# A change to a kernel

A Trainium2 kernel in raw Bass. Each change is traced through the code before it is run; then its result is given, and at the end why.

## The inputs

The reference program's inputs, by name, type and shape:

~~~text
x: float32 [4, 256, 256]
ctx_512: float32 [4, 256, 64]
g_xattn: float32 [1]
g_ffn: float32 [1]
L0_xattn_W0: float32 [8, 64, 32]
L0_xattn_a_self0: float32 [8, 32]
L0_xattn_a_neigh0: float32 [8, 32]
L0_xattn_b0: float32 [8, 32]
L0_xattn_W1: float32 [8, 256, 32]
L0_xattn_a_self1: float32 [8, 32]
L0_xattn_a_neigh1: float32 [8, 32]
L0_xattn_b1: float32 [8, 32]
L0_ffn_w_router: float32 [8, 256]
L0_ffn_wg: float32 [8, 640, 256]
L0_ffn_wu: float32 [8, 640, 256]
L0_ffn_wd: float32 [8, 256, 640]
L0_ffn_sg: float32 [2, 640, 256]
L0_ffn_su: float32 [2, 640, 256]
L0_ffn_sd: float32 [2, 256, 640]
~~~

## The kernel

This version passes the check below. Parts that the changes do not touch are left out, as marked.

~~~python
import itertools
from contextlib import ExitStack
import concourse.bass as bass
from concourse import mybir
F32 = mybir.dt.float32
BF16 = mybir.dt.bfloat16
U32 = mybir.dt.uint32
I32 = mybir.dt.int32
ALU = mybir.AluOpType
ACT = mybir.ActivationFunctionType
AX = mybir.AxisListType
P = 128
B, N, D = 4, 256, 256
F_IN = 64
HEADS, FO = 8, 32
E, NSH, I = 8, 2, 640
T = B * N
HV = N // P
TT = T // P
KC = D // P
IC = I // P
TOPK = 2
SLOT_TILES = TOPK * TT + E - 1
REGION = T + P
REGIONS = E + 1
ROW = D + 8
W_COL, ID_COL = D, D + 1
QUAD = 4
UNITS = HV * HEADS // QUAD
LAYERS = 2
LEAK = 0.2
MASK = 1e10
EPS = 1e-5
BIG = 3.0e38
GU = 2 * I
W_GU, W_DOWN = KC * GU, IC * D
W_EXP = W_GU + W_DOWN
SHARED_AT = E * W_EXP
SHARED_DOWN_AT = SHARED_AT + NSH * W_GU
GATE_CHUNKS = ((0, 256), (256, 256), (512, 128))
SIDES = 2
KINDS = 2
T_ROWS = KINDS * HEADS
T_AT, S_AT, WA_COLS = 0, T_ROWS, T_ROWS + HEADS
A_COLS = SIDES * HEADS
RAMPS = 17
PIECES = NSH * IC
DOWNS = ((0, 0), (0, 1), (1, 0), (1, 1))
FILL_ORDER = (0, 1, 2, 3, 4, 5, 6, PIECES, 7, 8, 9, PIECES + 1, PIECES + 2, PIECES + 3)
SLOTS_IN = 6
RING = 3
WEIGHTS_AHEAD = 2
PEELED = 4
ROUTED_LOOPS = (SLOT_TILES - WEIGHTS_AHEAD - PEELED) // SLOTS_IN
QUADS = HEADS // QUAD
ORDER = ((0, 0), (1, 0), (2, 0), (0, 1), (3, 0), (1, 1), (2, 1), (3, 1))
STREAM = len(ORDER)
ALL_UNITS = STREAM * UNITS
LAST = STREAM - 1
PAIR = 2
AHEAD = 4
def second_layer(L):
    return 0 <= L < STREAM and ORDER[L][1] == 1
def step_after(n, steps):
    return UNITS * (ORDER.index((n, 1)) + 1) + steps
TURN_X_NORM = {step_after(n, UNITS): n for n in range(PAIR)}
COPY_X_NORM = {step_after(n, UNITS + 1): n for n in range(PAIR)}
CHOOSE = {step_after(n, UNITS + 2 + k): (n, k) for n in range(PAIR) for k in range(2)}
PLACE_FIRST = step_after(0, 2 * UNITS + 1)
def routers_before(w):
    return sum(1 for at in COPY_X_NORM if at < w)
def layer_of(n, layer):
    return ORDER.index((n, layer))
def nodes_at(L):
    ready = UNITS * (L - 2) + 1
    if ORDER[L][1] == 1:
        ready = max(ready, UNITS * (layer_of(ORDER[L][0], 0) + 1) + 2)
    return ready
NODES_AT = {nodes_at(L): L for L in range(PAIR, STREAM)}
FIRST_FILL = step_after(0, UNITS + 1)
SECOND_FILL = step_after(1, UNITS + 1)
def filler_slots(w):
    if w < FIRST_FILL:
        return ()
    if w < SECOND_FILL:
        first = 2 * (w - FIRST_FILL) - 1
        return tuple((0, FILL_ORDER[s]) if 0 <= s < len(FILL_ORDER) else None for s in (first, first + 1))
    first = 2 * (w - SECOND_FILL) - 1
    return tuple((1, s) if s >= 0 else None for s in (first, first + 1))
FILLED = 2 * (ALL_UNITS - SECOND_FILL) - 1
def piece_bank(n, i):
    return (PIECES * (n - 1) + i) % 3 if n > 0 else i % 2
def gate_col(i):
    c0, cw = GATE_CHUNKS[i * P // 256]
    return 2 * c0 + i * P - c0, 2 * c0 + cw + i * P - c0
def build(nc, x, ctx_t, w0, w1, w0_t, w1_t, a_cols, gates, bias_t, w_router, w_routed, w_shared, t_rows, slots, out):
    with ExitStack() as stack:
        def sb(name, shape, dt=F32):
            return stack.enter_context(nc.sbuf_tensor(name, shape, dt))[(slice(None),) * len(shape)]
        def bank(name, shape, dt=F32):
            return stack.enter_context(nc.psum_tensor(name, shape, dt))[(slice(None),) * len(shape)]
        def sem(name):
            return stack.enter_context(nc.semaphore(name))
# ... lines 104 to 106 left out
        x_norm_t = [sb(f"x_norm_t{c}", [P, KC, N]) for c in range(PAIR)]
# ... lines 108 to 110 left out
        tanh_gates = sb("tanh_gates", [P, 2])
# ... lines 112 to 121 left out
        LATE = 7
# ... lines 123 to 137 left out
        x_in = [carve([P, HV, D]) if n < PAIR else sb(f"x_in{n}", [P, HV, D]) for n in range(B)]
        spare_in = tile_in.rearrange("p s r -> p (s r)")
        spare_t = tile_t.rearrange("p s k n -> p (s k n)")
        mask = [carve([P, HV, D]) for n in range(PAIR)] + [
            spare_in[:, n * HV * D:(n + 1) * HV * D].rearrange("p (h d) -> p h d", h=HV) for n in range(B - PAIR)]
        ctx_sb = [carve([P, N]) for c in range(PAIR)]
# ... lines 144 to 146 left out
        a_sb = carve([P, LAYERS * KC, A_COLS])
        gates_sb = carve([P, 2])
        t_wide = [carve([P, QUADS * KINDS, QUAD * N]) for c in range(PAIR)]
# ... lines 150 to 159 left out
        stats = [carve([P, HV, 8]) for c in range(PAIR)]
# ... lines 161 to 165 left out
        rows = [[carve([P, HV, ROW]) for k in range(TOPK)] for n in range(PAIR)] + late_rows
        def bias_col(kind, layer, quad):
            a = layer * QUADS + quad
            return bias[:, kind, a:a + 1]
        ps_c = bank("ps_c", [P, 2, 512])
# ... lines 171 to 174 left out
        ps_o = bank("ps_o", [P, 512])
        ps_n = bank("ps_n", [P, 512])
        ps_chunk = (ps_c[:, 0, :], ps_c[:, 1, :], ps_n)
        ps_wide = (ps_c.rearrange("p a n -> p (a n)"), ps_pt)
        ld_w0, ld_w1, ld_router = sem("ld_w0"), sem("ld_w1"), sem("ld_router")
        ld_w0_t, ld_w1_t, ld_a, ld_gates = sem("ld_w0_t"), sem("ld_w1_t"), sem("ld_a"), sem("ld_gates")
        ld_x = [sem(f"ld_x{n}") for n in range(B)]
        ld_ctx = [sem(f"ld_ctx{c}") for c in range(PAIR)]
        ld_shared = sem("ld_shared")
        ld_expert = [sem(f"ld_expert{e}") for e in range(E)]
        ring_filled = sem("ring_filled")
        const_step, ident_ready = sem("const_step"), sem("ident_ready")
        ramp_ready = sem("ramp_ready")
        wide_ready, wide_copied = sem("wide_ready"), sem("wide_copied")
        nodes_ready, t_copied, s_copied = sem("nodes_ready"), sem("t_copied"), sem("s_copied")
        st_t = sem("st_t")
        ld_t = [[sem(f"ld_t{c}{quad}") for quad in range(QUADS)] for c in range(PAIR)]
        pads_ready, st_pads = sem("pads_ready"), sem("st_pads")
        gates_ready, wa_summed, wa_ready = sem("gates_ready"), sem("wa_summed"), sem("wa_ready")
        dstep, bn_ready, var_ready, inv_ready, mask_ready = sem("dstep"), sem("bn_ready"), sem("var_ready"), sem("inv_ready"), sem("mask_ready")
        mask_step, moment_step, squares_ready, var_step = sem("mask_step"), sem("moment_step"), sem("squares_ready"), sem("var_step")
        pool_passed = sem("pool_passed")
        feat_ready, feat_copied = sem("feat_ready"), sem("feat_copied")
        bent_ready, max_ready = sem("bent_ready"), sem("max_ready")
# ... lines 199 to 222 left out
        before = sb("before", [P, HV * E])
# ... lines 224 to 246 left out
        @block.sync
        def _(sp):
            def load_ctx(n):
                sp.dma_start(ctx_sb[n % PAIR][0:F_IN, :], ctx_t[n]).then_inc(ld_ctx[n % PAIR], 16)
            def load_x(n):
                sp.dma_start(x_in[n], x[n * N:(n + 1) * N, :].rearrange("(h p) d -> p h d", p=P)).then_inc(ld_x[n], 16)
            sp.dma_start(a_sb, a_cols.rearrange("(c p) a -> p c a", p=P)).then_inc(ld_a, 16)
            load_x(0)
            load_ctx(1)
            load_x(1)
            sp.dma_start(w0_sb[0:F_IN, :], w0).then_inc(ld_w0, 16)
            sp.dma_start(gates_sb, gates.rearrange("(o d) -> o d", o=1).to_broadcast([P, 2])).then_inc(ld_gates, 16)
            sp.dma_start(w1_t_sb, w1_t.rearrange("(k p) n -> p k n", p=P)).then_inc(ld_w1_t, 16)
            sp.dma_start(w1_sb, w1.rearrange("(k p) n -> p k n", p=P)).then_inc(ld_w1, 16)
# ... lines 261 to 264 left out
            def spread_rows(L):
                c = L % PAIR
                sp.wait_ge(t_copied, L)
                sp.dma_start(t_rows[L], t_few[c][0:T_ROWS, :]).then_inc(st_t, 16)
                if L >= PAIR:
                    sp.wait_ge(max_ready, UNITS * (L - 1))
                sp.wait_ge(st_t, 16 * L)
                for quad in range(QUADS):
                    half = KINDS * QUAD
                    src = t_rows[L, quad * half:(quad + 1) * half, :].rearrange("(o r) n -> o (r n)", o=1)
                    sp.dma_start(t_wide[c][:, quad * KINDS:(quad + 1) * KINDS, :].rearrange("p k n -> p (k n)"),
                                 src.to_broadcast([P, half * N])).then_inc(ld_t[c][quad], 16)
# ... lines 277 to 292 left out
            def load_tile(j, slot):
                row = sp.value_load(row_i[0:1, bass.ds(j, 1)], min_val=0, max_val=REGION * REGIONS - P)
                sp.dma_start(tile_in[:, slot, :], slots[bass.ds(row, P), :]).then_inc(r_ld[slot], 16)
# ... lines 296 to 306 left out
            FULL = SLOT_TILES // SLOTS_IN - 1
# ... lines 308 to 317 left out
        def _(pool):
# ... lines 319 to 328 left out
            for ramp, step, first, mult in ((ramp_pri, -1, E, 0), (ramp_128, P, 0, 0), (ramp_tile, 1, 0, 0),
                                            (ramp_region, REGION, 0, 0), (next_row, REGION, 0, 0), (token_id, P, 0, 1), (ramp_row, 0, 0, 1)):
                pool.iota(ramp, pattern=[[step, ramp.shape[1]]], base=first, channel_multiplier=mult,
                          allow_small_or_imprecise_dtypes=True).then_inc(ramp_ready, 1)
            pool.memset(zero_row, 0.0).then_inc(fill_step, 1)
            pool.memset(pad_row, 0.0).then_inc(fill_step, 1)
# ... lines 335 to 340 left out
            def power(nth, c):
                if 0 < nth < B:
                    pool.wait_ge(squares_ready, nth)
                    pool.tensor_scalar(stats[c][:, :, 7:8], stats[c][:, :, 7:8], 1.0 / D, EPS, ALU.mult, ALU.add).then_inc(var_step, 1)
                    pool.wait_ge(var_step, nth)
                else:
                    pool.wait_ge(var_ready, 1 if nth == 0 else nth - B + 2)
                pool.tensor_tensor(stats[c][:, :, 7:8], stats[c][:, :, 7:8], minus_half.rearrange("p (a o) -> p a o", o=1),
                                   ALU.pow).then_inc(inv_ready, 1)
            def copy_rows(n):
                pool.wait_ge(x_norm_ready, HV * n + HV)
                pool.sem_inc(pool_passed, 1)
                pool.tensor_copy(rows[n][1][:, :, 0:D], rows[n][0][:, :, 0:D]).then_inc(rows_copied, 1)
            def send_rows(n):
                pool.wait_ge(sent_ready, n + 1)
                pool.sem_inc(pool_passed, 1)
                for k in range(TOPK):
                    for half in range(HV):
                        pool.indirect_dma_start(
                            out=slots, out_offset=bass.IndirectOffsetOnAxis(ap=pos[:, n, k, half:half + 1], axis=0),
                            in_=rows[n][k][:, half, :], in_offset=None).then_inc(st_early_rows if n < PAIR else st_late_rows, 16)
            def make_mask(n, c):
                pool.wait_ge(inv_ready, n + 1)
                for half in range(HV):
                    pool.tensor_scalar(mask[n][:, half, :], x_in[n][:, half, :], stats[c][:, half, 6:7], stats[c][:, half, 7:8],
                                       ALU.subtract, ALU.mult).then_inc(mask_step, 1)
                pool.wait_ge(mask_step, HV * (n + 1))
                pool.tensor_scalar(mask[n], mask[n], 1.0, MASK, ALU.subtract, ALU.mult).then_inc(mask_ready, 1)
            for n in range(B):
                power(n, n % PAIR)
                make_mask(n, n % PAIR)
            for n in range(B):
                if n == 2:
                    send_rows(0)
                if n == 3:
                    send_rows(1)
                power(B + n, n % PAIR)
# ... lines 378 to 387 left out
            def add_tile(j, slot, y_slot):
                pool.wait_ge(r_ysb, j + 1)
                pool.sem_inc(pool_passed, 1)
                pool.indirect_dma_start(
                    out=out, out_offset=bass.IndirectOffsetOnAxis(ap=tile_in[:, slot, ID_COL:ID_COL + 1].bitcast(U32), axis=0),
                    in_=y_sb[:, y_slot, :], in_offset=None, compute_op=ALU.add).then_inc(r_add, 16)
                pool.wait_ge(r_add, 16 * (j + 1))
# ... lines 395 to 400 left out
        def _(pe):
            def feature_sources(L):
                n, layer = ORDER[L]
                if layer == 0:
                    v = ctx_sb[n % PAIR]
                    return [(v[0:F_IN, :], w0_sb[0:F_IN, :], wa_sb[0:F_IN, 0, :])]
                return [(h0_t[n][:, k, :], w1_sb[:, k, :], wa_sb[:, 1 + k, :]) for k in range(KC)]
            def sources_ready(L):
                n, layer = ORDER[L]
                if layer == 0:
                    pe.wait_ge(ld_ctx[n % PAIR], 16 * (n // PAIR + 1))
                else:
                    pe.wait_ge(wa_ready, 2)
                    pe.wait_ge(h0_ready, n + 1)
            def nodes(L):
# ... lines 416 to 428 left out
                mm.then_inc(nodes_ready, 1)
            def sum_columns(layer):
                rows_in = F_IN if layer == 0 else P
                for k in range(1 if layer == 0 else KC):
                    for c in range(KC):
                        lhs = w0_t_sb[:, c, :] if layer == 0 else w1_t_sb[:, c, k * P:(k + 1) * P]
                        mm = pe.matmul(ps_t[0:rows_in, k * A_COLS:(k + 1) * A_COLS], lhs, a_sb[:, layer * KC + c, :],
                                       start=(c == 0), stop=(c == KC - 1))
                mm.then_inc(wa_summed, 1)
            def first_wide(quad):
                v, w, wa = feature_sources(0)[0]
                for i in range(QUAD):
                    a = T_AT + quad * KINDS * QUAD + i
                    mm = pe.matmul(ps_wide[quad][:, i * N:(i + 1) * N], wa[:, a:a + 1].to_broadcast([F_IN, P]), v, start=True, stop=True)
                mm.then_inc(wide_ready, 1)
            def features(L):
                if ORDER[L][1] == 1:
# ... lines 446 to 454 left out
                                       start=(k == 0), stop=(k == len(src) - 1))
                mm.then_inc(feat_ready, 1)
            def turn(w):
                pe.wait_ge(probs_ready, w + 1)
                if w == 0:
                    pe.wait_ge(wide_copied, QUADS)
                else:
                    pe.wait_ge(probs_copied, w)
                for i in range(QUAD * HV):
                    mm = pe.transpose(ps_pt[:, i * P:(i + 1) * P], logits[:, w % AHEAD, i * P:(i + 1) * P], ident)
                mm.then_inc(probs_turned, 1)
            def weigh(w):
                L, u = w // UNITS, w % UNITS
# ... lines 468 to 482 left out
            def turn_rows(src, done):
                for half in range(HV):
                    for k in range(KC):
                        mm = pe.transpose(ps_t[:, (k * HV + half) * P:(k * HV + half + 1) * P],
                                          src[:, half, k * P:(k + 1) * P], ident)
                mm.then_inc(done, 1)
            def spread_inverse(L):
                pe.wait_ge(sums_inverted, L + 1)
                pe.wait_ge(feat_copied, min(L + 2, STREAM))
                if L > 0:
                    pe.wait_ge(invb_copied, L)
                for quad in range(QUADS):
                    for half in range(HV):
                        a = half * HEADS + quad * QUAD
                        v = inv_wide[:, a:a + QUAD, :].rearrange("p h f -> p (h f)")
                        mm = pe.transpose(ps_f[:, quad * N + half * P:quad * N + (half + 1) * P], v, ident)
                mm.then_inc(invb_turned, 1)
            def turn_h1(L):
                n = ORDER[L][0]
                pe.wait_ge(h1_ready, n + 1)
                for half in range(HV):
                    for quad in range(QUADS):
                        mm = pe.transpose(ps_t[:, half * D + quad * P:half * D + (quad + 1) * P],
                                          elu[L % PAIR][:, quad, half * P:(half + 1) * P], ident)
                mm.then_inc(h1_turned, 1)
            def turn_x_norm(n):
                pe.wait_ge(x_norm_ready, HV * (n + 1))
                turn_rows(rows[n][0], x_norm_turned)
            def router(n, dst):
                pe.wait_ge(x_norm_copied, n + 1)
                for half in range(HV):
                    for k in range(KC):
                        mm = pe.matmul(dst[:, half * E:(half + 1) * E], x_norm_t[n % PAIR][:, k, half * P:(half + 1) * P],
                                       router_w[:, k, :], start=(k == 0), stop=(k == KC - 1))
                mm.then_inc(router_ready, 1)
            def ranks(n, dst):
                pe.wait_ge(both_ready, n + 1)
                first, second = both_bf[:, 0:E], both_bf[:, E:2 * E]
                pe.matmul(dst[:, 0:E], below, first, start=True, stop=True)
                pe.matmul(dst[:, E:2 * E], below, second, start=True, stop=False)
                pe.matmul(dst[:, E:2 * E], ones_bf, first, start=False, stop=True)
                pe.matmul(dst[:, 2 * E:3 * E], ones_bf, first, start=True, stop=False)
                pe.matmul(dst[:, 2 * E:3 * E], ones_bf, second, start=False, stop=True).then_inc(ranks_ready, 1)
            def gate_up(n, i, dst):
                base = SHARED_AT + i // IC * W_GU
                for part, col in enumerate(gate_col(i % IC)):
                    for k in range(KC):
                        a = base + k * GU + col
                        mm = pe.matmul(dst[:, part * N:(part + 1) * N], weights[:, a:a + P],
                                       x_norm_t[n % PAIR][:, k, :], start=(k == 0), stop=(k == KC - 1))
                mm.then_inc(gu_ready, 1)
            def down(n, half, e, dst):
                for i in range(IC):
                    a = SHARED_DOWN_AT + e * W_DOWN + i * D
                    mm = pe.matmul(dst, hid_shared[:, e, i, half * P:(half + 1) * P], weights[:, a:a + D],
                                   start=(e == 0 and i == 0), stop=(e == NSH - 1 and i == IC - 1))
                if half == HV - 1 and e == NSH - 1:
                    mm.then_inc(y_ready, 1)
            def shared_piece(n, i):
                m = PIECES * (n - 1) + i
                if i == 0:
                    pe.wait_ge(x_norm_copied, n + 1)
                if m == 2:
                    pe.wait_ge(y_saved, 1)
                if m >= 3:
                    pe.wait_ge(hid_ready, PIECES * n + i - 2)
                gate_up(n, i, ps_chunk[piece_bank(n, i)])
            def filler(slot):
                n, piece = slot
                if n > 0:
                    shared_piece(n, piece)
                    return
                if piece == 0:
                    pe.wait_ge(ld_shared, 16)
                    pe.wait_ge(x_norm_copied, n + 1)
                if piece < PIECES:
                    if piece >= 2:
                        pe.wait_ge(hid_ready, PIECES * n + piece - 1)
                    gate_up(n, piece, ps_chunk[piece_bank(n, piece)])
                else:
                    half, e = DOWNS[piece - PIECES]
                    if piece == PIECES:
                        pe.wait_ge(t_copied, STREAM - 1)
                        pe.wait_ge(s_copied, STREAM)
                    pe.wait_ge(hid_ready, PIECES * n + IC * (e + 1))
                    down(n, half, e, ps_n[:, half * D:(half + 1) * D])
            pe.wait_ge(ident_ready, 1)
            pe.wait_ge(ld_a, 16)
            pe.wait_ge(ld_w0_t, 16)
            sum_columns(0)
            sources_ready(0)
            pe.wait_ge(wa_ready, 1)
            first_wide(0)
# ... lines 576 to 583 left out
            for w in range(ALL_UNITS):
# ... lines 585 to 603 left out
                if w == PLACE_FIRST:
                    ranks(0, ps_t)
                if slots_now and slots_now[1]:
                    filler(slots_now[1])
                if u == 3:
                    spread_inverse(L)
                if w in TURN_X_NORM:
                    pe.wait_ge(h1_read, TURN_X_NORM[w] + 1)
                    turn_x_norm(TURN_X_NORM[w])
            def shared_down(n, e, half):
                pe.wait_ge(hid_ready, PIECES * n + IC * (e + 1))
                if e == 0 and half == 0:
                    pe.wait_ge(probs_copied, ALL_UNITS)
                    if n > PAIR:
                        pe.wait_ge(y_saved, n - 1)
                down(n, half, e, ps_y[:, half, n % PAIR, :])
# ... lines 620 to 651 left out
            def turn_in(q, r):
                j = SLOTS_IN * q + r
                pe.wait_ge(r_ld[r % SLOTS_IN], 16 * (q + r // SLOTS_IN + 1))
                if not isinstance(j, int) or j >= 1:
                    pe.wait_ge(r_xtc, j)
                for k in range(KC):
                    mm = pe.transpose(ps_t[:, k * P:(k + 1) * P], tile_in[:, r % SLOTS_IN, k * P:(k + 1) * P], ident)
                mm.then_inc(r_xt, 1)
# ... lines 660 to 674 left out
            def down_at(q, r):
                e = pe.value_load(expert_i[0:1, bass.ds(SLOTS_IN * q + r, 1)], min_val=0, max_val=E - 1)
                return e * W_EXP
            def down_tile(q, r):
                j = SLOTS_IN * q + r
                off = down_at(q, r)
                pe.wait_ge(r_hid, 3 * j + 2)
                if not isinstance(j, int) or j >= 1:
                    pe.wait_ge(r_ysb, j)
                for i in range(IC):
                    if i == IC - 1:
                        pe.wait_ge(r_hid, 3 * j + 3)
                    mm = pe.matmul(ps_o[:, 0:D], hid_t[:, r % 2, i * P:(i + 1) * P],
                                   weights[:, bass.ds(off + (W_GU + i * D), D)], start=(i == 0), stop=(i == IC - 1))
                mm.then_inc(r_y, 1)
            def step(q, r):
                s = SLOTS_IN * q + r
                inner = not isinstance(s, int)
                if inner or s < SLOT_TILES:
                    gate_chunk(q, r, 0)
                if inner or s + 1 < SLOT_TILES:
                    turn_in(q, r + 1)
                if inner or s >= 1:
                    down_tile(q, r - 1)
                if inner or s < SLOT_TILES:
                    gate_chunk(q, r, 1)
                    gate_chunk(q, r, 2)
# ... lines 702 to 713 left out
                    step(q, r)
            for s in range(PEELED + SLOTS_IN * ROUTED_LOOPS, SLOT_TILES + 1):
                step(0, s)
        @block.scalar
        def _(act):
            act.dma_start(w0_t_sb, w0_t.rearrange("(k p) n -> p k n", p=P)).then_inc(ld_w0_t, 16)
            act.dma_start(ctx_sb[0][0:F_IN, :], ctx_t[0]).then_inc(ld_ctx[0], 16)
            act.wait_ge(ld_gates, 16)
            act.activation(tanh_gates, gates_sb, ACT.Tanh).then_inc(gates_ready, 1)
            def copy_features(L):
                act.wait_ge(feat_ready, L + 1)
                if L >= PAIR:
                    act.wait_ge(o_ready, L - PAIR + 1)
                act.activation(feat[L % PAIR].rearrange("p a d -> p (a d)"), ps_f, ACT.Copy).then_inc(feat_copied, 1)
            def mask_stats(n):
                c = n % PAIR
                act.wait_ge(ld_x[n], 16)
                if n >= PAIR:
                    act.wait_ge(mask_ready, n - PAIR + 1)
                for half in range(HV):
                    act.activation(hidden[:, half * D:(half + 1) * D], x_in[n][:, half, :], ACT.Copy,
                                   accum_out=stats[c][:, half, 4:5]).then_inc(moment_step, 1)
                act.wait_ge(moment_step, 2 * HV * (n - 1) + HV)
                act.activation(stats[c][:, :, 6:7], stats[c][:, :, 4:5], ACT.Copy, scale=1.0 / D).then_inc(moment_step, 1)
                act.activation(stats[c][:, :, 5:6], stats[c][:, :, 4:5], ACT.Copy, scale=-1.0 / D).then_inc(moment_step, 1)
                act.wait_ge(moment_step, 2 * HV * n)
                for half in range(HV):
                    ins = act.activation(hidden[:, half * D:(half + 1) * D], x_in[n][:, half, :], ACT.Square,
                                         bias=stats[c][:, half, 5:6], accum_out=stats[c][:, half, 7:8])
                ins.then_inc(squares_ready, 1)
            def copy_first_wide(quad):
                act.wait_ge(wide_ready, quad + 1)
                act.activation(t_wide[0][:, KINDS * quad, :], ps_wide[quad], ACT.Copy)
                act.activation(t_wide[0][:, KINDS * quad + 1, :], ps_wide[quad], ACT.Copy, scale=LEAK).then_inc(wide_copied, 1)
            def copy_nodes(L):
                act.wait_ge(nodes_ready, L + 1)
                if L >= PAIR:
                    act.wait_ge(max_ready, UNITS * (L - 1))
                act.activation(s_cols[L % PAIR].rearrange("p a h -> p (a h)"), ps_n[:, N:N + HV * HEADS], ACT.Copy).then_inc(s_copied, 1)
                if L > PAIR:
                    act.wait_ge(st_t, 16 * (L - PAIR))
                if L > 0:
                    act.activation(t_few[L % PAIR][0:T_ROWS, :], ps_n[0:T_ROWS, 0:N], ACT.Copy).then_inc(t_copied, 1)
            def exponent(w):
                L, u = w // UNITS, w % UNITS
                act.wait_ge(max_ready, w + 1)
                for i in range(QUAD):
                    v = logits[:, w % AHEAD, i * N:(i + 1) * N]
                    s = u * QUAD + i
                    ins = act.activation(v, v, ACT.Exp, bias=neg_max[:, w % AHEAD, i:i + 1], scale=-1.0,
                                         accum_out=sums[:, L % PAIR, s:s + 1])
                ins.then_inc(probs_ready, 1)
            def copy_turned(w):
                act.wait_ge(probs_turned, w + 1)
                act.activation(probs_t[:, w % 2, :], ps_pt, ACT.Copy).then_inc(probs_copied, 1)
            def copy_inverse(L):
                act.wait_ge(invb_turned, L + 1)
                if L > 0:
                    act.wait_ge(o_read, L)
                act.activation(invb.rearrange("p a n -> p (a n)"), ps_f, ACT.Copy).then_inc(invb_copied, 1)
            def elu_exponent(L):
                act.wait_ge(o_read, L + 1)
                for quad in range(QUADS):
                    ins = act.activation(att_exp[:, quad, :], att[:, quad, :], ACT.Exp, bias=bias_col(0, ORDER[L][1], quad))
                ins.then_inc(exp_ready, 1)
            def copy_x_norm(n):
                act.wait_ge(x_norm_turned, n + 1)
                act.activation(x_norm_t[n % PAIR].rearrange("p k n -> p (k n)"), ps_t, ACT.Copy).then_inc(x_norm_copied, 1)
            def router_exponent(n, src):
                act.wait_ge(router_ready, n + 1)
                if n > 0:
                    act.wait_ge(both_ready, n)
                act.activation(router_exp, src[:, 0:HV * E].rearrange("p (a e) -> p a e", a=HV), ACT.Exp, scale=-1.0).then_inc(router_exped, 1)
            def tanh_piece(n, i, s):
                act.wait_ge(gu_ready, PIECES * n + i + 1)
                act.activation(gate_tanh[:, s, :], ps_chunk[s][:, 0:N], ACT.Tanh, scale=0.5).then_inc(tanh_ready, 1)
            def store_base(n):
                act.wait_ge(y_saved, n + 1)
                act.dma_start(out[n * N:(n + 1) * N, :].rearrange("(h p) d -> p h d", p=P), y_sb).then_inc(st_base, 16)
            mask_stats(1)
            copy_first_wide(0)
            copy_nodes(0)
            copy_first_wide(1)
            copy_nodes(1)
            copy_features(0)
            exponent(0)
            copy_features(1)
            for w in range(ALL_UNITS):
                L, u = w // UNITS, w % UNITS
                slots_now = filler_slots(w)
                if u == 0 and L > 0:
                    copy_inverse(L - 1)
                if w in COPY_X_NORM:
                    copy_x_norm(COPY_X_NORM[w])
                if u == 2 and 2 <= L + 1 < STREAM:
                    copy_features(L + 1)
                if w + 1 < ALL_UNITS:
                    exponent(w + 1)
                if slots_now and slots_now[0] and slots_now[0][1] < PIECES:
                    tanh_piece(*slots_now[0], piece_bank(*slots_now[0]))
                if u == 1 and L > 0:
                    elu_exponent(L - 1)
                copy_turned(w)
                if w in NODES_AT:
                    copy_nodes(NODES_AT[w])
                if w == 0:
                    mask_stats(2)
                if w == UNITS:
                    mask_stats(3)
                if w in COPY_X_NORM:
                    router_exponent(COPY_X_NORM[w], ps_t)
                if slots_now and slots_now[1] and slots_now[1][1] < PIECES:
                    tanh_piece(*slots_now[1], piece_bank(*slots_now[1]))
                if w == SECOND_FILL:
                    store_base(0)
            def shared_tanh(n, i):
                tanh_piece(n, i, piece_bank(n, i))
# ... lines 831 to 846 left out
            def tanh_chunk(s, c):
                cw = GATE_CHUNKS[c][1]
                act.wait_ge(r_gu, 3 * s + c + 1)
                act.activation(gate_tanh[:, c, 0:cw], ps_chunk[c][:, 0:cw], ACT.Tanh, scale=0.5).then_inc(r_tanh, 1)
            def fill_ring(q, r):
                e = act.value_load(expert_i[0:1, bass.ds(SLOTS_IN * q + r, 1)], min_val=0, max_val=E - 1)
                act.activation(ring[r % RING], weights[:, bass.ds(e * W_EXP, W_GU)], ACT.Copy).then_inc(ring_filled, 1)
            def copy_in(q, r):
                act.wait_ge(r_xt, SLOTS_IN * q + r + 1)
                act.activation(tile_t[:, r % 2, :, :].rearrange("p a b -> p (a b)"), ps_t[:, 0:D], ACT.Copy).then_inc(r_xtc, 1)
            def step(q, r):
                s = SLOTS_IN * q + r
                inner = not isinstance(s, int)
                if inner or s < SLOT_TILES:
                    tanh_chunk(s, 0)
                if inner or s + 1 < SLOT_TILES:
                    copy_in(q, r + 1)
                if inner or s + WEIGHTS_AHEAD < SLOT_TILES:
                    fill_ring(q, r + WEIGHTS_AHEAD)
                if inner or s < SLOT_TILES:
                    tanh_chunk(s, 1)
                    tanh_chunk(s, 2)
# ... lines 869 to 884 left out
        def _(dve):
            count = [0]
            def link(ins):
                count[0] += 1
                ins.then_inc(dstep, 1)
                dve.wait_ge(dstep, count[0])
            def weigh_columns(layer):
                dve.wait_ge(wa_summed, layer + 1)
                if layer == 0:
                    wa, sums_a = wa_sb[0:F_IN, 0:1, :], ps_t[0:F_IN, 0:A_COLS].rearrange("p (k a) -> p k a", k=1)
                else:
                    wa, sums_a = wa_sb[:, 1:1 + KC, :], ps_t[:, 0:KC * A_COLS].rearrange("p (k a) -> p k a", k=KC)
                both = wa[:, :, T_AT:T_AT + T_ROWS].rearrange("p k (q d i) -> p k q d i", q=QUADS, d=KINDS)
                neigh = sums_a[:, :, 0:HEADS].rearrange("p k (q i) -> p k q i", q=QUADS)
                dve.tensor_copy(both[:, :, :, 0, :], neigh)
                dve.tensor_scalar(both[:, :, :, 1, :], neigh, LEAK, None, ALU.mult)
                dve.tensor_scalar(wa[:, :, S_AT:S_AT + HEADS], sums_a[:, :, HEADS:A_COLS], 1.0 - LEAK, None, ALU.mult
                                  ).then_inc(wa_ready, 1)
            def row_stats(src, c, nth):
                for half in range(HV):
                    dve.bn_stats(stats[c][:, half, 0:6], src[:, half, :]).then_inc(bn_ready, 1)
                dve.wait_ge(bn_ready, HV * nth)
                for half in range(HV):
                    ins = dve.bn_aggr(stats[c][:, half, 6:8], stats[c][:, half, 0:6])
                link(ins)
                dve.tensor_scalar(stats[c][:, :, 7:8], stats[c][:, :, 7:8], EPS, None, ALU.add).then_inc(var_ready, 1)
            def first_mask_stats():
                dve.wait_ge(ld_x[0], 16)
                row_stats(x_in[0], 0, 1)
            def mask_max(w):
                L, u = w // UNITS, w % UNITS
                n, layer = ORDER[L]
                half, quad, c = u // 2, u % 2, L % PAIR
                if w >= AHEAD:
                    dve.wait_ge(probs_turned, w - AHEAD + 1)
                if u == 0:
                    dve.wait_ge(s_copied, L + 1)
                if L == 0:
                    dve.wait_ge(wide_copied, quad + 1)
                else:
                    dve.wait_ge(ld_t[c][quad], 16 * ((L + 1) // PAIR if c else L // PAIR))
                for i in range(QUAD):
                    h = quad * QUAD + i
                    ins = dve.scalar_tensor_tensor(out=logits[:, w % AHEAD, i * N:(i + 1) * N],
                                                   in0=t_wide[c][:, KINDS * quad, i * N:(i + 1) * N],
                                                   scalar=s_cols[c][:, half, h:h + 1],
                                                   in1=t_wide[c][:, KINDS * quad + 1, i * N:(i + 1) * N], op0=ALU.add, op1=ALU.max)
                ins.then_inc(bent_ready, 1)
                if u == 0 and layer == 0:
                    dve.wait_ge(mask_ready, n + 1)
                dve.wait_ge(bent_ready, w + 1)
                for i in range(QUAD):
                    v = logits[:, w % AHEAD, i * N:(i + 1) * N]
                    ins = dve.tensor_tensor_reduce(v, v, mask[n][:, u // 2, :], -1.0, BIG, ALU.add, ALU.min,
                                                   neg_max[:, w % AHEAD, i:i + 1])
                ins.then_inc(max_ready, 1)
            def invert_sums(L):
                dve.wait_ge(probs_ready, UNITS * (L + 1))
                link(dve.reciprocal(o_inv, sums[:, L % PAIR, :]))
                dve.tensor_copy(inv_wide, o_inv.rearrange("p (h o) -> p h o", o=1).to_broadcast([P, HV * HEADS, FO])
                                ).then_inc(sums_inverted, 1)
            def divide(L):
                c = L % PAIR
                dve.wait_ge(o_ready, L + 1)
                dve.wait_ge(invb_copied, L + 1)
                dve.tensor_tensor(att, ps_o.rearrange("p (a n) -> p a n", a=QUADS), invb, ALU.mult).then_inc(o_read, 1)
                dve.wait_ge(o_read, L + 1)
                for quad in range(QUADS):
                    ins = dve.tensor_scalar(elu[c][:, quad, :], att[:, quad, :], bias_col(1, ORDER[L][1], quad),
                                            bias_col(2, ORDER[L][1], quad), ALU.max, ALU.add)
                link(ins)
            def end_elu(L):
                n, layer = ORDER[L]
                c = L % PAIR
                dve.wait_ge(exp_ready, L + 1)
                dst, done = (h0_t[n], h0_ready) if layer == 0 else (elu[c], h1_ready)
                dve.scalar_tensor_tensor(out=dst, in0=att_exp, scalar=1.0, in1=elu[c], op0=ALU.min, op1=ALU.add).then_inc(done, 1)
            def add_attention(n):
                dve.wait_ge(h1_turned, n + 1)
                dve.scalar_tensor_tensor(out=x_in[n], in0=ps_t.rearrange("p (h d) -> p h d", h=HV), scalar=tanh_gates[:, 0:1],
                                         in1=x_in[n], op0=ALU.mult, op1=ALU.add).then_inc(h1_read, 1)
                dve.wait_ge(h1_read, n + 1)
                row_stats(x_in[n], n % PAIR, n + 2)
            def normalise(n):
                c = n % PAIR
                dve.wait_ge(inv_ready, B + n + 1)
                for half in range(HV):
                    dve.tensor_scalar(rows[n][0][:, half, 0:D], x_in[n][:, half, :], stats[c][:, half, 6:7], stats[c][:, half, 7:8],
                                      ALU.subtract, ALU.mult).then_inc(x_norm_ready, 1)
            def silu_up(n, ready_tanh, ready_silu, ready_hid, s, w, gate, up, dst):
                dve.wait_ge(ready_tanh, n + 1)
                dve.scalar_tensor_tensor(out=gate_silu[:, s, 0:w], in0=gate_tanh[:, s, 0:w], scalar=1.0, in1=gate,
                                         op0=ALU.add, op1=ALU.mult).then_inc(ready_silu, 1)
                dve.wait_ge(ready_silu, n + 1)
                dve.scalar_tensor_tensor(out=dst, in0=gate_silu[:, s, 0:w], scalar=0.5, in1=up,
                                         op0=ALU.mult, op1=ALU.mult).then_inc(ready_hid, 1)
            def shared_piece(n, i, s):
                silu_up(PIECES * n + i, tanh_ready, silu_ready, hid_ready, s, N, ps_chunk[s][:, 0:N],
                        ps_chunk[s][:, N:2 * N], hid_shared[:, i // IC, i % IC, :])
            def save_base(n, src):
                dve.wait_ge(y_ready, n + 1)
                if n > 0:
                    dve.wait_ge(st_base, 16 * n)
                dve.scalar_tensor_tensor(out=y_sb, in0=src, scalar=tanh_gates[:, 1:2], in1=x_in[n],
                                         op0=ALU.mult, op1=ALU.add).then_inc(y_saved, 1)
            def over_experts(ap):
                return ap.rearrange("p (t o) -> p t o", o=1).to_broadcast([P, HV, E])
            def over_tiles(ap, n=HV):
                return ap.rearrange("p (o e) -> p o e", o=1).to_broadcast([P, n, E])
            def te(ap):
                return ap.rearrange("p (t e) -> p t e", e=E)
# ... lines 996 to 1028 left out
            def make_table():
# ... lines 1030 to 1050 left out
                dve.scalar_tensor_tensor(out=row_i, in0=expert_f, scalar=float(REGION), in1=start_r,
                                         op0=ALU.mult, op1=ALU.add).then_inc(table_ready, 1)
            def filled_piece(slot):
                if slot and slot[1] < PIECES:
                    shared_piece(*slot, piece_bank(*slot))
            def tail_piece(n, i):
                shared_piece(n, i, piece_bank(n, i))
            weigh_columns(0)
            first_mask_stats()
            mask_max(0)
            mask_max(1)
            weigh_columns(1)
            mask_max(2)
            for w in range(ALL_UNITS):
                L, u = w // UNITS, w % UNITS
                slots_now = filler_slots(w)
# ... lines 1067 to 1078 left out
                if w == 2:
                    dve.wait_ge(gates_ready, 1)
                    dve.wait_ge(ramp_ready, RAMPS)
                if u == 1 and L > 0:
# ... lines 1083 to 1121 left out
            def hidden_chunk(q, r, c):
                c0, cw = GATE_CHUNKS[c]
                silu_up(3 * (SLOTS_IN * q + r) + c, r_tanh, r_silu, r_hid, c, cw, ps_chunk[c][:, 0:cw],
                        ps_chunk[c][:, cw:2 * cw], hid_t[:, r % 2, c0:c0 + cw])
            def scale_output(q, r):
                j = SLOTS_IN * q + r
                dve.wait_ge(r_y, j + 1)
                if not isinstance(j, int) or j >= 2:
                    dve.wait_ge(r_add, 16 * (j - 1))
                dve.tensor_scalar(y_sb[:, r % 2, :], ps_o[:, 0:D], tile_in[:, r % SLOTS_IN, W_COL:W_COL + 1], None, ALU.mult
                                  ).then_inc(r_ysb, 1)
            def step(q, r):
                s = SLOTS_IN * q + r
                inner = not isinstance(s, int)
                if inner or s < SLOT_TILES:
                    hidden_chunk(q, r, 0)
                if inner or s >= 1:
                    scale_output(q, r - 1)
                if inner or s < SLOT_TILES:
                    hidden_chunk(q, r, 1)
                    hidden_chunk(q, r, 2)
# ... lines 1143 to 1151 left out
def kernel(x, ctx_512, g_xattn, g_ffn, L0_xattn_W0, L0_xattn_a_self0, L0_xattn_a_neigh0, L0_xattn_b0,
# ... lines 1153 to 1158 left out
    def gate_up_rows(gate, up):
        n = gate.shape[0]
        g = np.asarray(gate).transpose(0, 2, 1).reshape(n, KC, P, I)
        u = np.asarray(up).transpose(0, 2, 1).reshape(n, KC, P, I)
        cols = []
        for c0, cw in GATE_CHUNKS:
            cols += [g[..., c0:c0 + cw], u[..., c0:c0 + cw]]
        return np.concatenate(cols, -1)
    def down_rows(down):
        n = down.shape[0]
        return np.asarray(down).transpose(0, 2, 1).reshape(n, IC, P, D).transpose(0, 2, 1, 3).reshape(n, P, W_DOWN)
    def all_rows(gate, up, down):
        n = gate.shape[0]
        return [gate_up_rows(gate, up).transpose(0, 2, 1, 3).reshape(n, P, W_GU), down_rows(down)]
    def by_head(*sides):
        cols = np.zeros((HEADS, FO, len(sides), HEADS), np.float32)
        for i, a in enumerate(sides):
            for h in range(HEADS):
                cols[h, :, i, h] = np.asarray(a)[h]
        return cols.reshape(HEADS * FO, len(sides) * HEADS)
# ... lines 1179 to 1194 left out
    args = {n: nc.dram_tensor(n, a.shape, mybir.dt.from_np(a.dtype), kind="ExternalInput").ap()
            for n, a in arrays.items()}
    args["t_rows"] = nc.dram_tensor("t_rows", (STREAM, T_ROWS, N), mybir.dt.float32, kind="Internal").ap()
    args["slots"] = nc.dram_tensor("slots", (REGIONS * REGION, ROW), mybir.dt.float32, kind="Internal").ap()
    args["out"] = nc.dram_tensor("out", (T + P, D), mybir.dt.float32, kind="ExternalOutput").ap()
# ... lines 1200 to 1203 left out
~~~

## The check

Each version is built for the chip and then run in the instruction-level simulator with its race detector on. The run must end, and the outputs must be finite and agree with the reference within bounds. A version can fail by a data race, a semaphore race, a deadlock, NaN or inf, wrong values, a read of memory that it has not written, or a refusal by the build. The simulator fills memory that was never written with NaN and refuses most reads of bytes that still belong to an earlier tile.

## Change 1, to the kernel above

~~~diff
--- before.py
+++ after.py
@@ -53,6 +53,8 @@
 PEELED = 4
 ROUTED_LOOPS = (SLOT_TILES - WEIGHTS_AHEAD - PEELED) // SLOTS_IN
 QUADS = HEADS // QUAD
+WARM_FIRST = 8
+WARM_STEPS, WARM_EACH = 3, 3
 ORDER = ((0, 0), (1, 0), (2, 0), (0, 1), (3, 0), (1, 1), (2, 1), (3, 1))
 STREAM = len(ORDER)
 ALL_UNITS = STREAM * UNITS
@@ -185,7 +187,8 @@
         ring_filled = sem("ring_filled")
         const_step, ident_ready = sem("const_step"), sem("ident_ready")
         ramp_ready = sem("ramp_ready")
-        wide_ready, wide_copied = sem("wide_ready"), sem("wide_copied")
+        wide_ready, wide_copied, wide_scaled = sem("wide_ready"), sem("wide_copied"), sem("wide_scaled")
+        warm_ready, first_masked = sem("warm_ready"), sem("first_masked")
         nodes_ready, t_copied, s_copied = sem("nodes_ready"), sem("t_copied"), sem("s_copied")
         st_t = sem("st_t")
         ld_t = [[sem(f"ld_t{c}{quad}") for quad in range(QUADS)] for c in range(PAIR)]
@@ -250,7 +253,7 @@
                 sp.dma_start(ctx_sb[n % PAIR][0:F_IN, :], ctx_t[n]).then_inc(ld_ctx[n % PAIR], 16)
             def load_x(n):
                 sp.dma_start(x_in[n], x[n * N:(n + 1) * N, :].rearrange("(h p) d -> p h d", p=P)).then_inc(ld_x[n], 16)
-            sp.dma_start(a_sb, a_cols.rearrange("(c p) a -> p c a", p=P)).then_inc(ld_a, 16)
+            load_ctx(0)
             load_x(0)
             load_ctx(1)
             load_x(1)
@@ -364,11 +367,12 @@
                 for half in range(HV):
                     pool.tensor_scalar(mask[n][:, half, :], x_in[n][:, half, :], stats[c][:, half, 6:7], stats[c][:, half, 7:8],
                                        ALU.subtract, ALU.mult).then_inc(mask_step, 1)
-                pool.wait_ge(mask_step, HV * (n + 1))
+                pool.wait_ge(mask_step, HV * n)
                 pool.tensor_scalar(mask[n], mask[n], 1.0, MASK, ALU.subtract, ALU.mult).then_inc(mask_ready, 1)
             for n in range(B):
                 power(n, n % PAIR)
-                make_mask(n, n % PAIR)
+                if n > 0:
+                    make_mask(n, n % PAIR)
             for n in range(B):
                 if n == 2:
                     send_rows(0)
@@ -458,6 +462,7 @@
                 pe.wait_ge(probs_ready, w + 1)
                 if w == 0:
                     pe.wait_ge(wide_copied, QUADS)
+                    pe.wait_ge(bent_ready, QUADS)
                 else:
                     pe.wait_ge(probs_copied, w)
                 for i in range(QUAD * HV):
@@ -566,6 +571,11 @@
                         pe.wait_ge(s_copied, STREAM)
                     pe.wait_ge(hid_ready, PIECES * n + IC * (e + 1))
                     down(n, half, e, ps_n[:, half * D:(half + 1) * D])
+            def keep_warm(count):
+                for _ in range(count):
+                    pe.matmul(ps_o[:, 0:P], x_norm_t[0][:, 0, 0:P], x_norm_t[0][:, 1, 0:P], start=True, stop=True)
+            pe.wait_ge(warm_ready, 1)
+            keep_warm(WARM_FIRST)
             pe.wait_ge(ident_ready, 1)
             pe.wait_ge(ld_a, 16)
             pe.wait_ge(ld_w0_t, 16)
@@ -607,6 +617,8 @@
                     filler(slots_now[1])
                 if u == 3:
                     spread_inverse(L)
+                if w < WARM_STEPS:
+                    keep_warm(WARM_EACH)
                 if w in TURN_X_NORM:
                     pe.wait_ge(h1_read, TURN_X_NORM[w] + 1)
                     turn_x_norm(TURN_X_NORM[w])
@@ -717,9 +729,10 @@
         @block.scalar
         def _(act):
             act.dma_start(w0_t_sb, w0_t.rearrange("(k p) n -> p k n", p=P)).then_inc(ld_w0_t, 16)
-            act.dma_start(ctx_sb[0][0:F_IN, :], ctx_t[0]).then_inc(ld_ctx[0], 16)
-            act.wait_ge(ld_gates, 16)
-            act.activation(tanh_gates, gates_sb, ACT.Tanh).then_inc(gates_ready, 1)
+            act.dma_start(a_sb, a_cols.rearrange("(c p) a -> p c a", p=P)).then_inc(ld_a, 16)
+            def make_gates():
+                act.wait_ge(ld_gates, 16)
+                act.activation(tanh_gates, gates_sb, ACT.Tanh).then_inc(gates_ready, 1)
             def copy_features(L):
                 act.wait_ge(feat_ready, L + 1)
                 if L >= PAIR:
@@ -729,7 +742,7 @@
                 c = n % PAIR
                 act.wait_ge(ld_x[n], 16)
                 if n >= PAIR:
-                    act.wait_ge(mask_ready, n - PAIR + 1)
+                    act.wait_ge(*((mask_ready, n - PAIR) if n > PAIR else (first_masked, 1)))
                 for half in range(HV):
                     act.activation(hidden[:, half * D:(half + 1) * D], x_in[n][:, half, :], ACT.Copy,
                                    accum_out=stats[c][:, half, 4:5]).then_inc(moment_step, 1)
@@ -742,9 +755,10 @@
                                          bias=stats[c][:, half, 5:6], accum_out=stats[c][:, half, 7:8])
                 ins.then_inc(squares_ready, 1)
             def copy_first_wide(quad):
+                act.activation(t_wide[0][:, KINDS * quad, :], ps_wide[quad], ACT.Copy).then_inc(wide_copied, 1)
+            def scale_first_wide(quad):
                 act.wait_ge(wide_ready, quad + 1)
-                act.activation(t_wide[0][:, KINDS * quad, :], ps_wide[quad], ACT.Copy)
-                act.activation(t_wide[0][:, KINDS * quad + 1, :], ps_wide[quad], ACT.Copy, scale=LEAK).then_inc(wide_copied, 1)
+                act.activation(t_wide[0][:, KINDS * quad + 1, :], ps_wide[quad], ACT.Copy, scale=LEAK).then_inc(wide_scaled, 1)
             def copy_nodes(L):
                 act.wait_ge(nodes_ready, L + 1)
                 if L >= PAIR:
@@ -790,14 +804,16 @@
             def store_base(n):
                 act.wait_ge(y_saved, n + 1)
                 act.dma_start(out[n * N:(n + 1) * N, :].rearrange("(h p) d -> p h d", p=P), y_sb).then_inc(st_base, 16)
-            mask_stats(1)
+            scale_first_wide(0)
+            copy_nodes(0)
+            scale_first_wide(1)
             copy_first_wide(0)
-            copy_nodes(0)
             copy_first_wide(1)
             copy_nodes(1)
             copy_features(0)
             exponent(0)
             copy_features(1)
+            mask_stats(1)
             for w in range(ALL_UNITS):
                 L, u = w // UNITS, w % UNITS
                 slots_now = filler_slots(w)
@@ -817,6 +833,7 @@
                 if w in NODES_AT:
                     copy_nodes(NODES_AT[w])
                 if w == 0:
+                    make_gates()
                     mask_stats(2)
                 if w == UNITS:
                     mask_stats(3)
@@ -911,6 +928,14 @@
             def first_mask_stats():
                 dve.wait_ge(ld_x[0], 16)
                 row_stats(x_in[0], 0, 1)
+            def first_mask():
+                dve.wait_ge(inv_ready, 1)
+                for half in range(HV):
+                    ins = dve.tensor_scalar(mask[0][:, half, :], x_in[0][:, half, :], stats[0][:, half, 6:7], stats[0][:, half, 7:8],
+                                            ALU.subtract, ALU.mult)
+                link(ins)
+                dve.tensor_scalar(mask[0], mask[0], 1.0, MASK, ALU.subtract, ALU.mult).then_inc(first_masked, 1)
+                dve.wait_ge(first_masked, 1)
             def mask_max(w):
                 L, u = w // UNITS, w % UNITS
                 n, layer = ORDER[L]
@@ -920,18 +945,21 @@
                 if u == 0:
                     dve.wait_ge(s_copied, L + 1)
                 if L == 0:
-                    dve.wait_ge(wide_copied, quad + 1)
+                    dve.wait_ge(wide_scaled, quad + 1)
+                    if half > 0:
+                        dve.wait_ge(wide_copied, quad + 1)
                 else:
                     dve.wait_ge(ld_t[c][quad], 16 * ((L + 1) // PAIR if c else L // PAIR))
+                neigh = ps_wide[quad] if L == 0 and half == 0 else t_wide[c][:, KINDS * quad, :]
                 for i in range(QUAD):
                     h = quad * QUAD + i
                     ins = dve.scalar_tensor_tensor(out=logits[:, w % AHEAD, i * N:(i + 1) * N],
-                                                   in0=t_wide[c][:, KINDS * quad, i * N:(i + 1) * N],
+                                                   in0=neigh[:, i * N:(i + 1) * N],
                                                    scalar=s_cols[c][:, half, h:h + 1],
                                                    in1=t_wide[c][:, KINDS * quad + 1, i * N:(i + 1) * N], op0=ALU.add, op1=ALU.max)
                 ins.then_inc(bent_ready, 1)
-                if u == 0 and layer == 0:
-                    dve.wait_ge(mask_ready, n + 1)
+                if u == 0 and layer == 0 and n > 0:
+                    dve.wait_ge(mask_ready, n)
                 dve.wait_ge(bent_ready, w + 1)
                 for i in range(QUAD):
                     v = logits[:, w % AHEAD, i * N:(i + 1) * N]
@@ -1055,8 +1083,10 @@
                     shared_piece(*slot, piece_bank(*slot))
             def tail_piece(n, i):
                 shared_piece(n, i, piece_bank(n, i))
+            dve.memset(x_norm_t[0], 0.0).then_inc(warm_ready, 1)
             weigh_columns(0)
             first_mask_stats()
+            first_mask()
             mask_max(0)
             mask_max(1)
             weigh_columns(1)
~~~

### Trace

1. The hunks in order.
- Constants `WARM_FIRST = 8`, `WARM_STEPS, WARM_EACH = 3, 3`.
- New semaphores `wide_scaled`, `warm_ready`, `first_masked`.
- Sync queue: the `a_sb` load is replaced by `load_ctx(0)`. ACT queue: the reverse swap.
- Pool: `make_mask` runs only for n > 0, and its `mask_step` wait becomes `HV * n`.
- PE: `turn(0)` also waits `bent_ready` 2. `keep_warm` multiplies `x_norm_t[0]` into `ps_o[:, 0:P]`, eight times first, then three times at the ends of steps 0, 1 and 2.
- ACT: `make_gates` moves into step 0, `mask_stats` gets new waits, the first wide copies are split and reordered, and `mask_stats(1)` moves later.
- DVE: `first_mask` is new, `mask_max` reads `ps_wide` for L = 0 and half 0, mask waits are renumbered, and `x_norm_t[0]` gets a memset.

2. Loads. `load_ctx(0)` adds 16 to `ld_ctx[0]`, the count `sources_ready(0)` wants (`16 * (0 // 2 + 1)`). `a_sb` still adds 16 to `ld_a`, which PE waits for before `sum_columns(0)`. Each semaphore still has one first producer, so the swap closes.

3. Do the mask counts still match? Pool does masks 1, 2 and 3. `mask_step` reaches 2, 4, 6 and the waits are `HV * n` = 2, 4, 6. `mask_ready` reaches 1, 2, 3, and `mask_max` waits `mask_ready, n` for n = 1, 2, 3. `mask_stats(2)` reuses `stats[0]` and waits `first_masked` 1. `mask_stats(3)` reuses `stats[1]` and waits `mask_ready` 1, which is mask 1. Those match. Whether an omitted line waits for `mask_ready` 4 cannot be read.

4. Can `first_mask` hang or read stale statistics? `row_stats` raises `var_ready` to 1, Pool's `power(0, 0)` waits for it and raises `inv_ready` to 1, and DVE waits `inv_ready, 1`. `link(ins)` is on the second half's instruction, and the final in-place op follows the wait. DVE's queue is strict FIFO, so the second half's completion covers the first. DVE then waits `first_masked` 1 before `mask_max(0)` reads `mask[0]`. This closes.

5. Does moving `mask_stats(1)` after `exponent(0)` form a cycle? `exponent(0)` needs `max_ready` 1, hence `first_masked`, `inv_ready` 1 and `var_ready` 1. None needs `squares_ready`. `mask_max(4)` needs mask 1, whose squares come from ACT before its loop. Its `moment_step` waits are 2 and 4 for n = 1, 6 and 8 for n = 2, 10 and 12 for n = 3, unchanged. No cycle appears. `make_gates` in ACT step 0 precedes DVE's `gates_ready` wait at w = 2 and depends only on a load.

6. Wide data. `scale_first_wide(0)` waits `wide_ready` 1 and `scale_first_wide(1)` waits 2. Both precede the copies that have no wait of their own, so these read finished matmuls. For half 1 (w = 2, 3) DVE waits `wide_copied` 1 or 2 before reading the SBUF copy. For w = 0, 1 the waits are `wide_scaled` 1 and 2. Each new DVE op has one PSUM tensor input (`ps_wide`) and one SBUF input (`t_wide`), which is legal.

7. Is `ps_pt` overwritten while `mask_max(1)` still reads it? The bend at w = 1 raises `bent_ready` to 2, and `turn(0)` waits `pe.wait_ge(bent_ready, QUADS)` = 2 as well as `wide_copied` 2. The write follows both readers. `mask_max(1)` needs no turn, so no deadlock follows.

8. Can ACT and DVE read one bank together? After `scale_first_wide(1)`, ACT reads `ps_wide[0]` in `copy_first_wide(0)`. DVE in `mask_max(0)` reads `ps_wide[0]` after `wide_scaled` 1 and `s_copied` 1. Nothing orders those two reads, and the same holds for `ps_pt` at w = 1. The Trainium skill's PSUM page counts a ScalarE read against a VectorE read in one bank and quadrant as a collision. Both are reads, so no bytes race. DVE first has its statistics and mask to do, so overlap in time depends on the schedule. This stays open as a possible B.

9. `x_norm_t[0]`: DVE zeroes it and raises `warm_ready`, PE waits for 1. The later ACT write in `copy_x_norm(0)` follows `x_norm_turned`, issued by PE after all warm matmuls. `sb` allocates it outside `carve`. No unwritten read.

10. What else lives in `ps_o[:, 0:P]`? `divide(L)` reads `ps_o.rearrange("p (a n) -> p a n", a=QUADS)` times `invb`. `spread_inverse` fills the matching layout at `quad * N + half * P`. So columns 0:128 hold quad 0, half 0. `mask_max` sets `half, quad = u // 2, u % 2`, so that is unit 0, over all 128 partitions (four heads of 32). The body of `weigh` is partly left out; the layout is derived from its reader.

11. Is the result of `weigh(0)` in the bank before a warm matmul? The call sits in omitted lines, so its place must be bounded. `copy_turned(w)` writes `probs_t[:, w % 2, :]` after only `probs_turned` w + 1. Slot 0 is rewritten by `copy_turned(2)`, hence `weigh(0)` must precede `turn(2)` on PE, or the passing kernel would race. ACT runs `copy_turned(w)` in its step w, which suggests `turn(2)` no later than PE step 2. Warm matmuls stand near the end of the step body:
- w = 0: possibly before `weigh(0)`;
- w = 1: after it if weighing lags by one unit;
- w = 2: after `turn(2)` and thus after `weigh(0)`.

12. What does the w = 2 group do? `start=True` overwrites 128 rows by 128 columns with 0 · 0 sums, that is zero. PE writes land in issue order, so no race is reported. Later units write the other columns. `divide(0)` comes only after `o_ready` 1, needing unit 3. It therefore reads zeros for quad 0, half 0, instead of attention sums: `att` is 0 there, `elu` is only bias-derived, and `h0_t[0]` is wrong for 128 nodes and 128 features. Layer 1 of n = 0 uses it, and `add_attention(0)` puts the result into `x_in[0]`, scaled by `tanh_gates`. Every value stays finite.

13. The eight matmuls at the start write before any weighing, so they do no harm. No group runs at w = 3 or later, so other layers keep their sums.

14. Ranking. The lost unit 0 follows on every schedule once `turn(2)` is in PE step 2, which the slot reuse and ACT's loop support though the call is not printed. The bank read overlap is timing dependent. The forecast is finite wrong values from the warm matmuls in `ps_o[:, 0:P]`, with the ACT and DVE bank conflict as the second possibility.

Verdict before the run: it gives wrong values (chance of passing: 23 in 100).

### Result

The version failed with a data race.

~~~text
PsumBankConflict: PSUM bank conflict (core 0): Activation READ(ps_c) and the earlier DVE READ(ps_c) both use PSUM bank 0, partitions 0-31, and nothing orders them: the earlier instruction is DVE instruction #14 and engine Activation is only synchronized with DVE instructions through #4.
Prior Instruction I-4380 : DVE TensorScalarPtr out=[dt.float32@weights_set+17378:[[38400, 128], [1, 256]]] in=[dt.float32@ps_c_set+256:[[1024, 128], [1, 256]], dt.float32@weights_set+16067:[[38400, 128], [1, 1]], dt.float32@weights_set+8642:[[38400, 128], [1, 256]]] op0=AluOpType.add reverse0=False op1=AluOpType.max reverse1=False apply_transpose=False is_tensor_scalar_addr=False is_scalar_tensor_tensor=True is_tensor_tensor_scan=False negate_second_output=False 
Current Instruction I-3377 : ACT Activation out=[dt.float32@weights_set+7362:[[38400, 128], [1, 1024]]] in=[dt.float32@ps_c_set:[[1024, 128], [1, 1024]], 0, 1, 0] func=ActivationFunctionType.Copy  update:S[wide_copied]++1
~~~

## Trying a fix

Step 8: I-3377 is `copy_first_wide(0)`, I-4380 the i = 1 bend of `mask_max(0)`, both on `ps_c`. `copy_first_wide` must wait `bent_ready`, `quad + 1`, which covers `ps_pt` too. Step 12's likely overwrite by `keep_warm` is mended with unit 3's columns.

~~~diff
--- before.py
+++ after.py
@@ -574,5 +574,5 @@
             def keep_warm(count):
                 for _ in range(count):
-                    pe.matmul(ps_o[:, 0:P], x_norm_t[0][:, 0, 0:P], x_norm_t[0][:, 1, 0:P], start=True, stop=True)
+                    pe.matmul(ps_o[:, 3 * P:4 * P], x_norm_t[0][:, 0, 0:P], x_norm_t[0][:, 1, 0:P], start=True, stop=True)
             pe.wait_ge(warm_ready, 1)
             keep_warm(WARM_FIRST)
@@ -756,4 +756,5 @@
                 ins.then_inc(squares_ready, 1)
             def copy_first_wide(quad):
+                act.wait_ge(bent_ready, quad + 1)
                 act.activation(t_wide[0][:, KINDS * quad, :], ps_wide[quad], ACT.Copy).then_inc(wide_copied, 1)
             def scale_first_wide(quad):
~~~

`bent_ready` 1 and 2 put each ACT copy after the bend on its bank. Those bends need `wide_scaled` and `s_copied` 1, all raised earlier on ACT, so no cycle appears. The zeros in columns 384:512 come before unit 3 is weighed, which likely overwrites them or adds to zero. What remains is an unprinted wait on `mask_ready` or the unprinted place of `weigh`; a pass is likely. Chance of passing: 82 in 100.

The patched version failed with a data race.

~~~text
RaceCondition: Single-core race (core 0)
WRITE(hidden) without proper synchronization with prior op WRITE(hidden) which is Activation instruction #20, but this WRITE is only synchronized with Activation instructions through #19.
Prior Instruction I-3400 : ACT Activation wait:S[moment_step]>=4 out=[dt.float32@hidden_set:[[2560, 128], [1, 256]], dt.float32@weights_set+23877:[[38400, 128], [1, 1]]] in=[dt.float32@weights_set+4352:[[38400, 128], [1, 256]], dt.float32@weights_set+23875:[[38400, 128], [1, 1]], 1, 0] func=ActivationFunctionType.Square 
Current Instruction I-3413 : ACT Activation wait:S[first_masked]>=1 out=[dt.float32@hidden_set:[[2560, 128], [1, 256]], dt.float32@weights_set+23858:[[38400, 128], [1, 1]]] in=[dt.float32@x_in2_set:[[512, 128], [1, 256]], 0, 1, 0] func=ActivationFunctionType.Copy  update:S[moment_step]++1
~~~

### A second try, on top of the first

The bank conflict is gone from the message and a second fault shows. I-3400, ACT instruction #20, is the half 0 `ACT.Square` of `mask_stats(1)`; I-3413 is the half 0 `ACT.Copy` of `mask_stats(2)`, into the same 256 columns of `hidden`. The change put `mask_stats(1)` behind `exponent(0)`. What ACT waits for after it in step 0 reports older ACT work, and `first_masked` 1 needs no square, so ACT is synchronized only through #19. Before the change, later ACT increments came back through PE and DVE and likely covered the squares. The repair needs a wait on the previous squares. Only the last Square raises `squares_ready`, in order after half 0, once per call: 1 for n = 1, 2 for n = 2. So `mask_stats(n)` waits `n - 1`, which mends n = 3 as well and keeps the moved call.

~~~diff
--- before.py
+++ after.py
@@ -744,4 +744,5 @@
                 if n >= PAIR:
                     act.wait_ge(*((mask_ready, n - PAIR) if n > PAIR else (first_masked, 1)))
+                    act.wait_ge(squares_ready, n - 1)
                 for half in range(HV):
                     act.activation(hidden[:, half * D:(half + 1) * D], x_in[n][:, half, :], ACT.Copy,
~~~

The wait covers both Squares of the preceding call before either half of `hidden` is written again. ACT itself issued those Squares earlier, so no deadlock follows, and the next increment of `squares_ready` comes after the one counted. No count changes. The risk is a further hidden fault, from left-out waits or from the place of the warm matmuls; the order of statistics, masks and wide copies otherwise closes. Chance of passing: 84 in 100.

The patched version passed the check.

The run confirms that the check finds no fault left in the patched version, which was not run on a chip. Both waits cure their faults. For n = 3 there was nothing to mend, contrary to the second try: `copy_turned(2)` waits for `probs_turned` 3, which PE raises only after ACT's `exponent(2)`, issued behind the squares of `mask_stats(2)`, so the new wait is spare there. ACT's copies no longer overlap the bends, and `copy_nodes(1)` and `copy_features(0)`, queued behind them, also wait. `turn(0)` keeps a `bent_ready` wait that `wide_copied` 2 now implies. Moving the warm matmuls to columns 384:512 rests on left-out lines; no run tested it alone.

## Why change 1 failed

Two rules decide. The Trainium skill's PSUM page requires ScalarE and VectorE accesses to one bank and quadrant to be kept apart, reads against reads included. Before the change `mask_max(0)` waited `wide_copied` and read only `t_wide`, after ACT's reads of the bank.

The check also wants one engine's two writes to the same SBUF bytes ordered by a wait or an explicit drain. `mask_stats(1)` used to stand before the wide copies in ACT's queue, far ahead of `mask_stats(2)`; waits that likely covered its squares lay between.

Results on a chip can be wrong from the bank conflict: the PSUM page measured wrong data and an error for read against read when the two overlap in time.

The trace in hindsight. Step 8 found the exact pair and wrote "Nothing orders those two reads". It then called this timing dependent and said "no bytes race". The check judges missing order, not overlap, so the fault was certain on every schedule. Step 14 therefore ranked it wrongly, below an overwrite whose position in the PE loop step 11 only inferred.

Step 5 looked at the move of `mask_stats(1)` for a cycle and at its `moment_step` counts, but not at `hidden`, which each call writes anew. That second fault showed once the first was cured.

The overwrite of unit 0 in `ps_o[:, 0:P]` is likely, but no run showed it. The check stopped at other faults before any output was compared, and the patched version no longer writes those columns with warm matmuls.

To carry over. When a reader is moved from an SBUF copy to the PSUM bank that another engine is still copying out, look for a semaphore between the two reads. Without one, count it as a certain bank conflict in this check, not a matter of timing. When a call is moved within one queue, look also at the scratch tile that it shares with the next call, and at which wait covers its last write.
